# A change to a kernel

A Trainium2 kernel in raw Bass. Each change is traced through the code before it is run; then its result is given, and at the end why.

## The inputs

From the reference program:

~~~python
kernel_name = 'mk_macaron_d1_jaxref_r8_92c561'
_drawn_inputs = setup_inputs
def setup_inputs(seed: int=0):
    np.random.seed(seed)
    _w = jnp.asarray
    def _L0_attn_setup():
        import jax, jax.numpy as jnp
        import numpy as np
        B, L, D_INNER, N_STATE, DT_RANK = (2, 128, 256, 16, 64)
        key = jax.random.key(seed)
        k0, k1, k2, k3 = jax.random.split(key, 4)
        x = jax.random.normal(k0, (B, L, D_INNER), dtype=jnp.float32)
        W_x = jax.random.normal(k1, (DT_RANK + 2 * N_STATE, D_INNER), dtype=jnp.float32) * 0.02
        W_dt = jax.random.uniform(k2, (D_INNER, DT_RANK), minval=-0.1, maxval=0.1, dtype=jnp.float32)
        inv_dt_min = float(np.log(np.expm1(0.001)))
        inv_dt_max = float(np.log(np.expm1(0.1)))
        b_dt = jax.random.uniform(k3, (D_INNER,), minval=inv_dt_min, maxval=inv_dt_max, dtype=jnp.float32)
        A_log = jnp.log(jnp.broadcast_to(jnp.arange(1, N_STATE + 1, dtype=jnp.float32), (D_INNER, N_STATE)))
        D = jnp.ones((D_INNER,), dtype=jnp.float32)
        return {'x': x, 'W_x': W_x, 'W_dt': W_dt, 'b_dt': b_dt, 'A_log': A_log, 'D': D}
    _L0_attn_in = _L0_attn_setup()
    def _L0_ffn_setup():
        import jax, jax.numpy as jnp
        import numpy as np
        SEQ, BS, D, F, E = (128, 2, 256, 256, 8)
        key = jax.random.key(seed)
        ks = jax.random.split(key, 8)
        s = 0.02
        return {'hidden_states': jax.random.normal(ks[0], (SEQ, BS, D), jnp.float32), 'router_w': jax.random.normal(ks[1], (D, E), jnp.float32) * s, 'gate_w': jax.random.normal(ks[2], (E, D, F), jnp.float32) * s, 'up_w': jax.random.normal(ks[3], (E, D, F), jnp.float32) * s, 'down_w': jax.random.normal(ks[4], (E, F, D), jnp.float32) * s, 'shared_gate_w': jax.random.normal(ks[5], (D, F), jnp.float32) * s, 'shared_up_w': jax.random.normal(ks[6], (D, F), jnp.float32) * s, 'shared_down_w': jax.random.normal(ks[7], (F, D), jnp.float32) * s}
    _L0_ffn_in = _L0_ffn_setup()
    _d = {'L0_attn_x': _L0_attn_in['x'], 'L0_attn_W_x': _L0_attn_in['W_x'], 'L0_attn_W_dt': _L0_attn_in['W_dt'], 'L0_attn_b_dt': _L0_attn_in['b_dt'], 'L0_attn_A_log': _L0_attn_in['A_log'], 'L0_attn_D': _L0_attn_in['D'], 'L0_ffn_router_w': _L0_ffn_in['router_w'], 'L0_ffn_gate_w': _L0_ffn_in['gate_w'], 'L0_ffn_up_w': _L0_ffn_in['up_w'], 'L0_ffn_down_w': _L0_ffn_in['down_w'], 'L0_ffn_shared_gate_w': _L0_ffn_in['shared_gate_w'], 'L0_ffn_shared_up_w': _L0_ffn_in['shared_up_w'], 'L0_ffn_shared_down_w': _L0_ffn_in['shared_down_w']}
    _x0 = _d['L0_attn_x']
    _d['L0_attn_x'] = jax.random.normal(jax.random.fold_in(jax.random.key(seed), 1), (4, 512, 256), dtype=_x0.dtype)
    del _x0
    return _d
def setup_inputs(seed=0):
    import zlib
    import numpy as np
    out = dict(_drawn_inputs(seed))
    spreads = {'L0_attn_D': (1.0, 0.2)}
    factors = {'L0_attn_W_x': 4.722,
     'L0_attn_W_dt': 8.0,
     'L0_attn_b_dt': 7.197,
     'L0_attn_A_log': 6.79,
     'L0_ffn_router_w': 8.0,
     'L0_ffn_gate_w': 8.0,
     'L0_ffn_up_w': 8.0,
     'L0_ffn_down_w': 8.0,
     'L0_ffn_shared_gate_w': 4.54,
     'L0_ffn_shared_up_w': 4.483,
     'L0_ffn_shared_down_w': 4.482}
    for name, (base, spread) in spreads.items():
        noise = np.random.default_rng([zlib.crc32(name.encode()), seed]).standard_normal(out[name].shape)
        drawn = base * np.exp(spread * noise) if base else spread * noise
        out[name] = jnp.asarray(drawn.astype(out[name].dtype))
    for name, factor in factors.items():
        out[name] = (out[name] * factor).astype(out[name].dtype)
    return out
~~~

## The kernel

This version passes the check below. Parts that the changes do not touch are left out, as marked.

~~~python
from contextlib import ExitStack
import concourse.bass as bass
from concourse import mybir
ALU = mybir.AluOpType
ACT = mybir.ActivationFunctionType
AX = mybir.AxisListType
F32 = mybir.dt.float32
BF16 = mybir.dt.bfloat16
I32 = mybir.dt.int32
U32 = mybir.dt.uint32
P = 128
LN_EPS = 1e-5
def macaron_kernel(nc, x, w_xT, w_dtT, b_dt, a_log, d_skip, router_w, gate_w, up_w, down_w,
                   sh_gate_w, sh_up_w, sh_down_w, out):
    BATCH, L, D = x.shape
    E, _, F = gate_w.shape
    R = w_dtT.shape[0]
    N = a_log.shape[1]
    KC = D // P
    LT = L // P
    GT = BATCH * LT
# ... lines 22 to 29 left out
    TILE = [j // 2 + (j % 2) * WHOLE for j in range(NR)]
    WIDE = (D + 2, 2 * D + 4)
    XR = 7
    AHEAD = 3
# ... lines 34 to 41 stand in the diff
    assert D == F == KC * P and L == 512 and GT == 16 and E == 8 and NR == 18 and N == 16
    assert E * (P - 1) + (WHOLE - 1) * P < TOK and (TOK - WHOLE * P + E * (PROWS - 1)) // PROWS <= NQ
    x_rows = x.rearrange("b l d -> (b l) d").rearrange("(t p) d -> p t d", p=P)
    rows = [nc.dram_tensor(f"rows{r}", [TOK, WIDE[r]], F32, kind="Internal").ap() for r in range(RUNS)]
    row_tiles = [t.rearrange("(t p) w -> p t w", p=P) for t in rows]
# ... lines 47 to 52 stand in the diff
        def sb(name, shape, dt=F32):
            return ctx.enter_context(nc.sbuf_tensor(name, shape, dt))
        def sem(name):
            return ctx.enter_context(nc.semaphore(name))
# ... lines 57 to 70 left out
        dtx_t = sb("dtx_t", [P, 2, LT, D])
        ident = sb("ident", [P, P])
        before = sb("before", [P, P], BF16)
# ... lines 74 to 81 left out
        keep = sb("keep", [P, E, GT])
        stats = sb("stats", [P, GT, 6])
        mv = sb("mv", [P, GT, 2])
        var_eps = sb("var_eps", [P, GT])
# ... lines 86 to 98 stand in the diff
        whole_rows = sb("whole_rows", [P, E + 1])
        n_whole = sb("n_whole", [P, E])
        n_parts = sb("n_parts", [P, 3, E])
        parts_upto = sb("parts_upto", [P, E + 1])
        ones_e = sb("ones_e", [P, E])
        shift_e = sb("shift_e", [P, 2, E])
        slot_m = sb("slot_m", [P, 4, E, GT])
# ... lines 106 to 110 left out
        past = slot_m[:, 0:3].rearrange("p c e i -> p (c e i)")[:, 0:(WHOLE + NQ) * E].rearrange("p (j e) -> p j e", e=E)
# ... lines 112 to 121 left out
        dbx_t = sb("dbx_t", [P, TURNS, LT, D])
# ... lines 123 to 128 left out
        gu_of = [c_sb[:, 0:2], c_sb[:, 2:4]] + [dtx_t[:, u].rearrange("p (k a) d -> p k (a d)", k=KC) for u in range(2)] \
# ... lines 130 to 133 left out
        of_place = dbx_t[:, 0].rearrange("p i d -> p (i d)").bitcast(BF16).rearrange("p (i q) -> p i q", i=GT)
        here = dbx_t[:, 2].rearrange("p i d -> p (i d)")[:, 0:GT * NR].rearrange("p (i j) -> p i j", i=GT)
        ids = dbx_t[:, 1].rearrange("p i d -> p (i d)").bitcast(BF16)[:, 0:GT * 2 * NR].rearrange("p (i c j) -> p i c j", i=GT, c=2)
        log_w = tt[:].rearrange("p u a t -> p u (a t)")
        lg_sb = log_w[:, 0]
        proj = th[0:R + 2 * N].rearrange("p u f -> p (u f)")
        d_diag = q_sb[:, 0].rearrange("p (k t) -> p k t", k=KC)
# ... lines 141 to 146 stand in the diff
        T, Y = bank[2], bank[3]
        YA = bank[6:8]
        YS = bank[4:6]
        DBX = (pair[0], pair[2])
# ... lines 151 to 153 left out
        B_T = Y[:, 0:BATCH * LT * N].rearrange("p (b i n) -> p b i n", b=BATCH, i=LT)
        LG = Y.rearrange("p (i b e) -> p b i e", i=LT, b=BATCH)[:, :, :, 0:E]
        RANKS = Y[:, 0:E * GT]
        COUNTS = Y[:, E * GT:2 * E * GT]
        x_in = [sem(f"x_in{b}") for b in range(BATCH)]
        small_in = sem("small_in")
        a_log_in = sem("a_log_in")
        router_in = sem("router_in")
        shared_in = sem("shared_in")
        experts_in = sem("experts_in")
        consts = sem("consts")
        pool_chain = sem("pool_chain")
        dve_chain = sem("dve_chain")
        ln_stats, ln_rstd, ln_xn, ln_tp, ln_xnT = (sem(f"ln_{s}") for s in ("stats", "rstd", "xn", "tp", "xnT"))
        rt_lg, rt_lgc, rt_logits, rt_top, rt_exp, rt_onehot, rt_count, rt_read, rt_expert, rt_score, rt_place, rt_seq, rt_ids = (
            sem(f"rt_{s}") for s in ("lg", "lgc", "logits", "top", "exp", "onehot", "count", "read", "expert", "score", "place",
                                     "seq", "ids"))
        half_gu, half_tanh, half_mul, half_hidden = (sem(f"half_{s}") for s in ("gu", "tanh", "mul", "hidden"))
        sh_gu, sh_tanh, sh_mul, sh_hidden, sh_y, sh_x = (
            sem(f"sh_{s}") for s in ("gu", "tanh", "mul", "hidden", "y", "x"))
        ff_gu, ff_tanh, ff_mul, ff_hidden, ff_tp, ff_tpc, ff_y, ff_yc = (
            sem(f"ff_{s}") for s in ("gu", "tanh", "mul", "hidden", "tp", "tpc", "y", "yc"))
        ff_in = [sem(f"ff_in{u}") for u in range(XR)]
        rest_in = [sem(f"rest_in{u}") for u in range(XR)]
        ff_out = [sem(f"ff_out{u}") for u in range(4)]
        ln_shift = sem("ln_shift")
        wc_gu, wc_dn = sem("wc_gu"), sem("wc_dn")
        xn_out = sem("xn_out")
        rest_out = sem("rest_out")
        table_set = sem("table_set")
        xr_set = sem("xr_set")
        da_zero = sem("da_zero")
        back_in = [sem(f"back_in{b}") for b in range(BATCH)]
        back_x = sem("back_x")
        a_ready = sem("a_ready")
        pj_all, pj_copy, pj_bt, pj_btc, pj_z, pj_abs, pj_max, pj_exp, pj_w, pj_rest, pj_ln, pj_sum, pj_dt, pj_tp, pj_dtx = (
# ... lines 190 to 195 stand in the diff
        sc_last = sem("sc_last")
        def pj_bank(b, k):
            return YA[k] if b == 0 else T
        def turn_bank(c, q):
            return ((T, Y), (T, Y if q < 2 else T), (T, Y if q == GT // 2 - 1 else T))[c][q % 2]
        def shared_banks(r, b, fo):
            return (H[0], H[1]) if fo == 0 else (YS[0], YS[1]) if r == 1 or b in (0, 3) else (T, Y)
        def hidden_rows(r, b):
            return sg_h if (r, b) in ((0, 3), (1, 0)) else sh_h[:, b % 2]
# ... lines 205 to 211 stand in the diff
        def last_one(s):
            return s == STATES - 1
        def seq(b):
            return slice((b % 2) * L, (b % 2 + 1) * L)
# ... lines 216 to 227 left out
        def _(sp):
            def rows_of(b):
                return slice(b * LT, (b + 1) * LT)
            for b in range(BATCH):
                sp.dma_start(x_sb[:, rows_of(b), :], x_rows[:, rows_of(b), :]).then_inc(x_in[b], 16)
                if b == 0:
                    sp.dma_start(w_rt[:, :, 0:E], router_w.rearrange("(k p) e -> p k e", p=P)).then_inc(router_in, 16)
            sp.dma_start(w_gu[:, :, SHARED, 0:F], sh_gate_w.rearrange("(k p) f -> p k f", p=P)).then_inc(shared_in, 16)
            sp.dma_start(w_gu[:, :, SHARED, F:], sh_up_w.rearrange("(k p) f -> p k f", p=P)).then_inc(shared_in, 16)
            sp.dma_start(w_dn[:, :, SHARED, :], sh_down_w.rearrange("(k p) f -> p k f", p=P)).then_inc(shared_in, 16)
            for k in range(KC):
                for w, lo in ((gate_w, 0), (up_w, F)):
                    sp.dma_start(w_gu[:, k, 0:E, lo:lo + F],
                                 w[:, k * P:(k + 1) * P, :].rearrange("e p f -> p e f")).then_inc(experts_in, 16)
            sp.dma_start(w_x[:], w_xT.rearrange("(k p) r -> p k r", p=P)).then_inc(small_in, 16)
            sp.dma_start(w_dt[:], w_dtT).then_inc(small_in, 16)
            sp.dma_start(b_sb[:], b_dt).then_inc(small_in, 16)
            sp.dma_start(d_sb[:], d_skip).then_inc(small_in, 16)
            sp.dma_start(a_in[:], a_log.rearrange("(k p) n -> p k n", p=P)).then_inc(a_log_in, 16)
            def xn_rows(r):
                sp.wait_ge(rt_score, r + 1)
                for b in range(BATCH):
                    sp.dma_start(row_tiles[r][:, rows_of(b), 0:D + 2], xn_no[:, rows_of(b), :]).then_inc(xn_out, 16)
            def rest_rows(b):
                sp.wait_ge(sh_x, GT // 2 + LT // 2 * (b + 1))
                sp.dma_start(row_tiles[1][:, rows_of(b), D + 2:2 * D + 2], x_sb[:, rows_of(b), :]).then_inc(rest_out, 16)
            def rows_out(b):
                sp.wait_ge(pj_copy, b + 1)
                sp.dma_start(c_dram[b], proj[R + N:]).then_inc(c_rows, 16)
            def c_load(s):
                if s % N == 0:
                    sp.wait_ge(c_rows, 16 * (s // N + 1))
# ... lines 260 to 265 stand in the diff
                             down_w[:, k * P:(k + 1) * P, :].rearrange("e p f -> p e f")).then_inc(experts_in, 16)
# ... lines 267 to 281 stand in the diff
            for u in range(4):
                sp.wait_ge(ff_out[u], 16 * uses(u) * RUNS)
        @block.gpsimd
        def _(pool):
            chain = [0]
            def link(ins):
                chain[0] += 1
                ins.then_inc(pool_chain, 1)
                pool.wait_ge(pool_chain, chain[0])
            nc.gpsimd.memset(ident[:], 0.0)
# ... lines 292 to 295 left out
            nc.gpsimd.memset(keep[:], 1.0)
# ... lines 297 to 304 left out
            link(nc.gpsimd.iota(part_no[:], [[0, 1]], base=0, channel_multiplier=1, allow_small_or_imprecise_dtypes=True))
            nc.gpsimd.affine_select(out=ident[:], in_=ident[:], compare_op=ALU.not_equal, fill=1.0, base=0,
# ... lines 307 to 309 left out
            nc.gpsimd.memset(keep[:, :, 0:1], 0.0).then_inc(consts, 1)
            nc.gpsimd.memset(xr, 0.0).then_inc(xr_set, 1)
            def rstd_of(c, b):
                tiles = slice(b * LT, (b + 1) * LT)
                pool.wait_ge(ln_stats, BATCH * c + b + 1)
                link(nc.gpsimd.tensor_scalar(var_eps[:, tiles], mv[:, tiles, 1], 1.0, LN_EPS, ALU.mult, ALU.add))
                nc.gpsimd.tensor_tensor(rstd[:, tiles], var_eps[:, tiles], neg_half[:], ALU.pow).then_inc(ln_rstd, 1)
            def shift(b):
                tiles = slice(b * LT, (b + 1) * LT)
                pool.wait_ge(ln_rstd, BATCH * 2 + b + 1)
                link(nc.gpsimd.tensor_tensor(mean_rstd[:], mv[:, tiles, 0], rstd[:, tiles], ALU.mult))
                nc.gpsimd.tensor_scalar(mean_rstd[:], mean_rstd[:], -1.0, None, ALU.mult).then_inc(ln_shift, 1)
            def normalise(c, b, tiles=range(LT)):
# ... lines 323 to 325 left out
                for i in (LT * b + t for t in tiles):
                    nc.gpsimd.tensor_scalar(xn[:, i], x_sb[:, i, :], mv[:, i, 0:1], rstd[:, i:i + 1],
                                            ALU.subtract, ALU.mult).then_inc(ln_xn, 1)
            def experts(r):
                rows_back = (token_out, out_flat)[r]
                def gather(j, lo, hi, source, done, row):
                    u = j % XR
                    nc.gpsimd.indirect_dma_start(
                        out=xr[:, u, lo:hi], out_offset=None, in_=source,
                        in_offset=bass.IndirectOffsetOnAxis(ap=row, axis=0),
# ... lines 336 to 340 left out
                else:
                    pool.wait_ge(sc_h, STATES)
                for j in range(XR):
                    gather(j, 0, WIDE[0], (rows[0], half_rows)[r], ff_in, (row_token, row_half[:, 0])[r][:, TILE[j]:TILE[j] + 1])
                if r == 1:
# ... lines 346 to 351 stand in the diff
                        out=rows_back, out_offset=bass.IndirectOffsetOnAxis(ap=row_token[:, TILE[j]:TILE[j] + 1], axis=0),
                        in_=y_sb[:, j % 4, :], in_offset=None, bounds_check=TOK - 1, oob_is_err=False).then_inc(ff_out[j % 4], 16)
                    if j + XR < NR:
                        gather(j + XR, 0, WIDE[r], rows[r], ff_in, row_token[:, TILE[j + XR]:TILE[j + XR] + 1])
# ... lines 356 to 359 left out
            def combine(b):
# ... lines 361 to 363 left out
                nc.gpsimd.tensor_tensor(x_sb[:, tiles], xn[:, tiles], x_sb[:, tiles], ALU.add).then_inc(back_x, 1)
            def scan(b):
                for n in range(N):
# ... lines 367 to 373 left out
                    nc.gpsimd.tensor_tensor(gs[:, s % 2], hs[:, s % RING], c_sb[:, s % RING].unsqueeze(1).to_broadcast([P, KC, L]),
                                            ALU.mult).then_inc(sc_g, 1)
# ... lines 376 to 393 left out
            for k in range(KC):
                nc.gpsimd.tensor_scalar(d_diag[:, k, :], ident[:], d_sb[:, k:k + 1], None, ALU.mult).then_inc(consts, 1)
# ... lines 396 to 404 left out
        def _(act):
            def ln_copy(c, q):
# ... lines 407 to 409 left out
                nc.scalar.activation(dst, src, ACT.Copy).then_inc(ln_xnT, 1)
# ... lines 411 to 413 left out
            def shared_tanh(r, b, fo):
# ... lines 415 to 418 left out
                nc.scalar.activation(sh_th[:, u % 2], shared_banks(r, b, fo)[0], ACT.Tanh, scale=0.5).then_inc(sh_tanh, 1)
            def tanh_piece(p):
# ... lines 421 to 425 left out
                nc.scalar.activation(th[:, 0], T[:, 0:L // 2], ACT.Tanh, scale=0.5).then_inc((half_tanh, sh_tanh)[h], 1)
            def routed(r):
                def tanh(j):
# ... lines 429 to 431 left out
                    nc.scalar.activation(th[:, j % 2], H[j % 2][:, 0:F], ACT.Tanh, scale=xr[:, j % XR, D:D + 1]).then_inc(ff_tanh, 1)
                def copy(j, lo=0, hi=4):
                    act.wait_ge(ff_tp, (NR + 2) * r + j + 2)
                    nc.scalar.activation(tt[:, (j + 1) % 2, lo:hi], T[:, lo * P:hi * P].rearrange("p (a t) -> p a t", t=P),
                                         ACT.Copy).then_inc(ff_tpc, 1)
                def part_dn(i, g):
# ... lines 438 to 440 left out
                    nc.scalar.activation(dn_part(i, g), w_dn[:, :, bass.ds(e, 1), :].squeeze(2), ACT.Copy).then_inc(wc_dn, 1)
# ... lines 442 to 451 left out
            def route_copy(r):
                act.wait_ge(rt_lg, r + 1)
                nc.scalar.activation(lg_sb, LG_T, ACT.Copy).then_inc(rt_lgc, 1)
            def route(r):
                act.wait_ge(rt_top, r + 1)
                nc.scalar.activation(score[:, 0], top[:], ACT.Exp, scale=-1.0).then_inc(rt_exp, 1)
            def project_copy(b):
# ... lines 459 to 462 left out
                nc.scalar.activation(proj, pj_bank(b, 0)[0:R + 2 * N, :], ACT.Copy).then_inc(pj_copy, 1)
# ... lines 464 to 469 left out
            def project_exp(b):
                act.wait_ge(pj_abs, KC * (b + 1))
                nc.scalar.activation(w_exp[:], w_exp[:], ACT.Exp, scale=-1.0).then_inc(pj_exp, 1)
# ... lines 473 to 477 left out
            def decay(s):
                if s >= RING:
                    act.wait_ge(sc_h, s - RING + 1)
                for k in range(KC):
                    nc.scalar.activation(da[:, s % RING, k, 1:L], dt_sb[:, k, seq(s // N)][:, 1:L], ACT.Exp,
                                         scale=a_neg[:, k, s % N:s % N + 1]).then_inc(sc_da, 1)
# ... lines 484 to 497 stand in the diff
                    act.wait_ge(ln_shift, 1)
                t = LT * b + i
                nc.scalar.activation(xn[:, t], x_sb[:, t, :], ACT.Identity, bias=mean_rstd[:, i:i + 1],
                                     scale=rstd[:, t:t + 1]).then_inc(ln_xn, 1)
# ... lines 502 to 506 left out
            def scan(b):
                more = b + 1 < BATCH
                for n in range(N):
# ... lines 510 to 515 left out
                    if N * b + n + AHEAD < STATES:
                        ahead(N * b + n + AHEAD)
                    if not more and n - 1 in PIECES:
                        tanh_piece(PIECES.index(n - 1))
# ... lines 520 to 551 left out
            nc.scalar.activation(a_neg[:], a_exp[:], ACT.Copy, scale=-1.0).then_inc(a_ready, 1)
# ... lines 553 to 582 left out
        def _(pe):
            def warm(to, times):
                for _ in range(times):
                    nc.tensor.matmul(to[:, 0:P], ident[:], ident[:], start=True, stop=True)
            def ln_transposes(c, q):
                pe.wait_ge(ln_xn, GT * c + 2 * q + 2)
                if c == 2:
# ... lines 590 to 592 left out
                    if q == GT // 2 - 1:
                        pe.wait_ge(sc_dve, states_by("dve", STATES))
                    pe.wait_ge(pj_dtx, 2 * min(q // 2 + 3, BATCH))
# ... lines 596 to 625 left out
            def count(r):
                pe.wait_ge(rt_onehot, r + 1)
                flat = onehot[:].rearrange("p e i -> p (e i)")
                nc.tensor.matmul(RANKS, before[:], flat, start=True, stop=True)
                nc.tensor.matmul(COUNTS, ones[:], flat, start=True, stop=True).then_inc(rt_count, 1)
# ... lines 631 to 637 left out
            def shared_down(r, b, halves=(0, 1)):
# ... lines 639 to 641 left out
                if (r, b) == (0, 2):
                    pe.wait_ge(ff_yc, NR)
                if (r, b) == (0, 3):
                    pe.wait_ge(pj_dtx, 2)
# ... lines 646 to 656 left out
            def shared_gate_up(r, b, fo, halves=(0, 1)):
# ... lines 658 to 661 left out
                elif (r, b) == (1, 1):
                    pe.wait_ge(sc_h, STATES - 1 + fo)
# ... lines 664 to 667 left out
                elif (r, b, fo) == (0, 2, 1):
                    pe.wait_ge(ff_yc, NR)
# ... lines 670 to 690 left out
            def routed(r):
# ... lines 692 to 709 left out
                def turn(j):
                    if j >= 0:
                        pe.wait_ge(ff_tpc, (NR + 2) * r + j + 1)
                    if j >= 1:
                        pe.wait_ge(ff_hidden, NR * r + j)
                        for k in range(KC):
                            last = nc.tensor.transpose(T[:, k * P:(k + 1) * P], h_sb[:, (j - 1) % 2, k * P:(k + 1) * P], ident[:])
                    if j + 1 < NR:
                        u = (j + 1) % XR
                        pe.wait_ge(ff_in[u], 16 * (xr_uses(u) * r + (j + 1) // XR + 1))
                        for k in range(KC):
                            last = nc.tensor.transpose(T[:, (2 + k) * P:(3 + k) * P], xr[:, u, k * P:(k + 1) * P], ident[:])
                    last.then_inc(ff_tp, 1)
                def down(j):
                    i, mixed = divmod(j, 2)
# ... lines 725 to 728 left out
                    if j >= 2:
                        pe.wait_ge(ff_yc, NR * r + j - 1)
                    elif j == 1:
                        pe.wait_ge(sh_x, (4, GT)[r])
                    for k in range(KC):
                        w = w_dn[:, k, bass.ds(e, 1), :].squeeze(1)
# ... lines 735 to 759 left out
            def project(b):
                lo = b * L
                pe.wait_ge(ln_xnT, GT // 2 + 2 * b + 2)
                if b > 0:
                    pe.wait_ge(ln_xnT, (GT // 2 + 6, GT // 2 + 6, GT + 2)[b - 1])
                    pe.wait_ge(pj_dtx, 2 * b)
                for k in range(KC):
                    mm = nc.tensor.matmul(pj_bank(b, 0)[0:R + 2 * N, :], w_x[:, k, :], xnT[:, k, lo:lo + L], start=(k == 0), stop=(k == KC - 1))
                mm.then_inc(pj_all, 1)
            def project_bt(b):
# ... lines 770 to 772 left out
                else:
                    pe.wait_ge(sc_dve, states_by("dve", N * (b - 1) + 4 + 3))
                for i in range(LT):
                    mm = nc.tensor.transpose(B_T[:, b, i, :], proj[R:R + N, i * P:(i + 1) * P], ident[R:R + N, R:R + N])
                mm.then_inc(pj_bt, 1)
# ... lines 778 to 784 left out
            def turn_dt(b, h):
                pe.wait_ge(pj_dt, KC * (b + 1))
                if b > 0 and h > 0:
                    pe.wait_ge(pj_dtx, 2 * b + h)
                dst = YA[h] if b == 0 else T
                for i in range(2):
                    for k in range(KC):
                        lo = (b % 2) * L + (2 * h + i) * P
                        mm = nc.tensor.transpose(dst[:, (i * KC + k) * P:(i * KC + k + 1) * P], dt_sb[:, k, lo:lo + P], ident[:])
                mm.then_inc(pj_tp, 1)
            def turn_dbx(s):
                if s >= 2:
                    pe.wait_ge(sc_h, s - 1)
                elif s == 0:
# ... lines 799 to 809 stand in the diff
                    pe.wait_ge(sh_x, GT // 2)
                elif s % N == 0:
                    pe.wait_ge(sc_x, KC * (s // N))
                if not last_one(s):
                    pe.wait_ge(sc_g, s + 1)
                for k in range(KC):
# ... lines 816 to 818 left out
                    for i in range(LT):
                        mm = nc.tensor.matmul(YA[k][:, i * P:(i + 1) * P], products[:, k, i * P:(i + 1) * P], ident[:],
                                              start=(s % N == 0 and i == 0), stop=(s % N == N - 1), is_transpose=True, skip_group_check=True)
                mm.then_inc(sc_tp, 1)
# ... lines 823 to 829 left out
            def scan(b):
                more = b + 1 < BATCH
                for n in range(N):
# ... lines 833 to 835 left out
                    if s + 2 < STATES:
# ... lines 837 to 842 left out
                    if s > 0:
                        add(s - 1)
                    if not more and n in PIECES:
                        shared_piece(PIECES.index(n))
# ... lines 847 to 906 left out
            add(STATES - 1)
# ... lines 908 to 926 left out
        def _(dve):
            chain = [0]
            def link(ins):
                chain[0] += 1
                ins.then_inc(dve_chain, 1)
                dve.wait_ge(dve_chain, chain[0])
            def stats_of(c, b):
                for i in range(LT * b, LT * (b + 1)):
                    last = nc.vector.bn_stats(stats[:, i], x_sb[:, i, :])
                link(last)
# ... lines 937 to 939 left out
            def normalise(c, b):
                dve.wait_ge(ln_stats, BATCH * c + b + 1)
                dve.wait_ge(ln_rstd, BATCH * c + b + 1)
                for i in range(LT * b, LT * (b + 1)):
                    nc.vector.tensor_scalar(xn[:, i], x_sb[:, i, :], mv[:, i, 0:1], rstd[:, i:i + 1],
                                            ALU.subtract, ALU.mult).then_inc(ln_xn, 1)
            def shared_hidden(r, b, fo):
# ... lines 947 to 949 left out
                nc.vector.scalar_tensor_tensor(out=sh_q[:, fo], in0=sh_th[:, fo], scalar=1.0, in1=gate,
                                               op0=ALU.add, op1=ALU.mult).then_inc(sh_mul, 1)
                dve.wait_ge(sh_mul, u + 1)
                nc.vector.tensor_tensor(hidden_rows(r, b)[:, fo], sh_q[:, fo], up, ALU.mult).then_inc(sh_hidden, 1)
            def hidden_piece(p):
                fo, part, n, h = piece(p)
                dve.wait_ge((half_tanh, sh_tanh)[h], n)
                nc.vector.scalar_tensor_tensor(out=th[:, 1], in0=th[:, 0], scalar=1.0, in1=T[:, 0:L // 2],
                                               op0=ALU.add, op1=ALU.mult).then_inc((half_mul, sh_mul)[h], 1)
                dve.wait_ge((half_mul, sh_mul)[h], n)
                nc.vector.tensor_tensor(hidden_rows(1, 0)[:, fo, part], th[:, 1], T[:, L // 2:],
                                        ALU.mult).then_inc((half_hidden, sh_hidden)[h], 1)
            def route(r):
# ... lines 963 to 974 stand in the diff
                link(nc.vector.tensor_scalar(score[:, 1], score[:, 0], 1.0, None, ALU.add))
                link(nc.vector.reciprocal(score[:, 2], score[:, 1]))
                nc.vector.tensor_scalar(xn_no[:, :, D], score[:, 2], 0.5, None, ALU.mult)
                nc.vector.scalar_tensor_tensor(out=xn_no[:, :, D + 1], in0=score[:, 2], scalar=0.25, in1=score[:, 2],
                                               op0=ALU.mult, op1=ALU.mult).then_inc(rt_score, 1)
# ... lines 980 to 993 stand in the diff
                nc.vector.tensor_scalar(whole_rows[:], whole_upto[:], float(P), None, ALU.mult)
                link(nc.vector.scalar_tensor_tensor(out=n_parts[:, 1], in0=n_whole[:], scalar=-float(PARTS), in1=n_parts[:, 0],
                                                    op0=ALU.mult, op1=ALU.add))
                link(nc.vector.tensor_scalar(n_parts[:, 2], n_parts[:, 1], 1.5 * 2.0 ** 23, -1.5 * 2.0 ** 23, ALU.add, ALU.add))
                nc.vector.tensor_scalar(shift_e[:, 0], whole_rows[:, 1:], -1.0, float(WHOLE * P), ALU.mult, ALU.add)
                nc.vector.tensor_tensor(slot_m[:, 2], slot_m[:, 1], whole_rows[:, 0:E].unsqueeze(2).to_broadcast([P, E, GT]), ALU.add)
# ... lines 1000 to 1007 stand in the diff
                if r == 1:
                    shared_result(1, 0)
                    shared_hidden(1, 2, 0)
                link(nc.vector.tensor_scalar(place[:, 0], slot_f[:], 1.0 / P, -(P / 2 - 0.5) / P, ALU.mult, ALU.add))
                link(nc.vector.tensor_scalar(place[:, 1], place[:, 0], 1.5 * 2.0 ** 23, -1.5 * 2.0 ** 23, ALU.add, ALU.add))
                link(nc.vector.scalar_tensor_tensor(out=place[:, 2], in0=place[:, 1], scalar=-float(P), in1=slot_f[:],
                                                    op0=ALU.mult, op1=ALU.add))
                link(nc.vector.tensor_tensor(here, tile_no[:, 0:NR].unsqueeze(1).to_broadcast([P, GT, NR]),
                                             place[:, 1].unsqueeze(2).to_broadcast([P, GT, NR]), ALU.is_equal))
                nc.vector.tensor_tensor(ids[:, :, 0], here, tile_one[:].unsqueeze(2).to_broadcast([P, GT, NR]), ALU.mult)
                nc.vector.tensor_scalar(ids[:, :, 1], here, part_no[:, 0:1], None, ALU.mult)
                for half in range(2):
                    some = slice(half * GT // 2, (half + 1) * GT // 2)
                    nc.vector.tensor_tensor(of_place[:, some], col_no[:].unsqueeze(1).to_broadcast([P, GT // 2, P]),
                                            place[:, 2, some].unsqueeze(2).to_broadcast([P, GT // 2, P]),
                                            ALU.is_equal).then_inc(rt_place, 1)
            def tile_experts(r):
                nc.vector.tensor_tensor(past[:, 0:WHOLE], whole_upto[:, 1:].unsqueeze(1).to_broadcast([P, WHOLE, E]),
                                        tile_no[:, 0:WHOLE].unsqueeze(2).to_broadcast([P, WHOLE, E]), ALU.is_le)
                link(nc.vector.tensor_tensor(past[:, WHOLE:], parts_upto[:, 1:].unsqueeze(1).to_broadcast([P, NQ, E]),
                                             tile_no[:].unsqueeze(2).to_broadcast([P, NQ, E]), ALU.is_le))
                link(nc.vector.tensor_reduce(expert_f[:], past, AX.X, ALU.add))
                nc.vector.tensor_scalar(expert[:], expert_f[:], float(E - 1), None, ALU.min).then_inc(rt_expert, 1)
            def row_ids(r):
                dve.wait_ge(rt_seq, r + 1)
                link(nc.vector.tensor_scalar(row_f[:, 0], SEQ[r][:, 0], float(P), -float(P), ALU.mult, ALU.add))
                link(nc.vector.tensor_tensor(row_f[:, 1], row_f[:, 0], SEQ[r][:, 1], ALU.add))
                link(nc.vector.tensor_scalar(row_f[:, 0], row_f[:, 1], 0.0, float(2 * TOK), ALU.is_lt, ALU.mult))
                if r == 0:
                    nc.vector.tensor_tensor(row_token[:], row_f[:, 1], row_f[:, 0], ALU.add).then_inc(rt_ids, 1)
                else:
                    link(nc.vector.tensor_tensor(row_f[:, 1], row_f[:, 1], row_f[:, 0], ALU.add))
                    for h in range(2):
                        nc.vector.tensor_scalar(row_half[:, h], row_f[:, 1], 2.0, float(h), ALU.mult, ALU.add)
                    nc.vector.tensor_copy(row_token[:], row_f[:, 1]).then_inc(rt_ids, 1)
            def shared_result(r, b, halves=(0, 1)):
                for q in (2 * b + h for h in halves):
                    dve.wait_ge(sh_y, (GT // 2) * r + q + 1)
                    rows = x_sb[:, 2 * q:2 * q + 2]
                    nc.vector.scalar_tensor_tensor(out=rows, in0=shared_out(r, q).rearrange("p (i d) -> p i d", i=2), scalar=0.25,
                                                   in1=rows, op0=ALU.mult, op1=ALU.add).then_inc(sh_x, 1)
            def part_gu(r, i, g):
# ... lines 1050 to 1054 left out
                nc.vector.tensor_copy(gu_part(i, g), w_gu[:, :, bass.ds(e, 1), :].squeeze(2)).then_inc(wc_gu, 1)
# ... lines 1056 to 1061 left out
            def routed(r):
                def hidden(j):
                    u = j % 2
                    dve.wait_ge(ff_tanh, NR * r + j + 1)
                    nc.vector.scalar_tensor_tensor(out=q_sb[:, u], in0=th[:, u], scalar=1.0, in1=H[u][:, 0:F],
                                                   op0=ALU.add, op1=ALU.mult).then_inc(ff_mul, 1)
# ... lines 1068 to 1070 left out
                    nc.vector.tensor_tensor(h_sb[:, u], q_sb[:, u], H[u][:, F:], ALU.mult).then_inc(ff_hidden, 1)
                def result(j):
# ... lines 1073 to 1078 left out
                    if r == 0:
                        nc.vector.tensor_scalar(y_sb[:, u], YR[j % 2][:, 0:D], xr[:, j % XR, D + 1:D + 2], None,
                                                ALU.mult).then_inc(ff_yc, 1)
                    else:
                        nc.vector.scalar_tensor_tensor(out=y_sb[:, u], in0=YR[j % 2][:, 0:D], scalar=xr[:, j % XR, D + 1:D + 2],
                                                       in1=xr[:, j % XR, D + 2:2 * D + 2], op0=ALU.mult, op1=ALU.add).then_inc(ff_yc, 1)
# ... lines 1085 to 1092 left out
            def combine(b):
# ... lines 1094 to 1096 left out
                nc.vector.tensor_tensor(x_sb[:, tiles], xn[:, tiles], x_sb[:, tiles], ALU.add).then_inc(back_x, 1)
            def project_bt(b):
                dve.wait_ge(pj_bt, b + 1)
                nc.vector.tensor_copy(b_t[:, b], B_T[:, b]).then_inc(pj_btc, 1)
            def project_w(b, k):
# ... lines 1102 to 1106 left out
                nc.vector.tensor_scalar(pj_bank(b, k), w_exp[:, k], 1.0, -1.0, ALU.add, ALU.add).then_inc(pj_w, 1)
                dve.wait_ge(pj_w, KC * b + k + 1)
                nc.vector.tensor_tensor(pj_bank(b, k), w_exp[:, k], pj_bank(b, k), ALU.subtract).then_inc(pj_rest, 1)
            def project_dt(b, k):
                dve.wait_ge(pj_ln, b + 1)
                dve.wait_ge(pj_rest, KC * b + k + 1)
                nc.vector.tensor_tensor(pj_bank(b, k), log_w[:, k], pj_bank(b, k), ALU.add).then_inc(pj_sum, 1)
                dve.wait_ge(pj_sum, KC * b + k + 1)
                nc.vector.tensor_tensor(dt_sb[:, k, seq(b)], pj_bank(b, k), dt_sb[:, k, seq(b)], ALU.add).then_inc(pj_dt, 1)
            def project_dtx(b, h):
                dve.wait_ge(pj_tp, 2 * b + h + 1)
                src = (YA[h] if b == 0 else T).rearrange("p (i d) -> p i d", i=2)
                nc.vector.tensor_tensor(dtx_t[:, b % 2, 2 * h:2 * h + 2, :], src, xn[:, LT * b + 2 * h:LT * b + 2 * h + 2, :],
                                        ALU.mult).then_inc(pj_dtx, 1)
# ... lines 1121 to 1133 stand in the diff
                for n in range(N):
                    s = N * b + n
                    if s + 2 < STATES:
                        outer(s + 2)
                    dve.wait_ge(sc_dbx, s + 1)
# ... lines 1139 to 1143 left out
                    flat = "p k t -> p (k t)"
                    nc.vector.tensor_tensor_scan(hs[:, s % RING].rearrange(flat), da[:, s % RING].rearrange(flat),
                                                 DBX[s % 2][:, :, :].rearrange(flat), 0.0, ALU.mult, ALU.add).then_inc(sc_h, 1)
# ... lines 1147 to 1151 left out
                    if not more and n - 2 in PIECES:
                        hidden_piece(PIECES.index(n - 2))
# ... lines 1154 to 1167 left out
            def last_product():
                dve.wait_ge(sc_h, STATES)
                dve.wait_ge(c_in[(STATES - 1) % RING], 16 * ((STATES - 1) // RING + 1))
                dve.wait_ge(sc_dbx, STATES)
                for k in range(KC):
                    nc.vector.tensor_tensor(last[:, k], hs[:, (STATES - 1) % RING, k], c_sb[:, (STATES - 1) % RING],
                                            ALU.mult).then_inc(sc_last, 1)
            def add_y(b):
                dve.wait_ge(sc_tp, N * (b + 1))
                for k in range(KC):
                    rows = x_sb[:, b * LT:(b + 1) * LT, k * P:(k + 1) * P]
                    nc.vector.tensor_tensor(rows, rows, YA[k].rearrange("p (i d) -> p i d", i=LT), ALU.add).then_inc(sc_x, 1)
# ... lines 1180 to 1264 left out
~~~

## The check

Each version is built for the chip and then run in the instruction-level simulator with its race detector on. The run must end, and the outputs must be finite and agree with the reference within bounds. A version can fail by a data race, a semaphore race, a deadlock, NaN or inf, wrong values, a read of memory that it has not written, or a refusal by the build. The simulator fills memory that was never written with NaN and refuses most reads of bytes that still belong to an earlier tile.

## Change 1, to the kernel above

~~~diff
--- before.py
+++ after.py
@@ -34,8 +34,11 @@
     RING = 4
     TURNS = 3
     STATES = BATCH * N
-    BY_DVE = (((2, 2, 2, 1, 1, 2, 2, 2, 1, 2, 1, 1, 0, 1, 0, 1),) + ((1, 1, 2, 1, 1, 2, 2, 2, 0, 0, 0, 1, 0, 1, 0, 1),) * 2
-              + ((1, 1, 2, 1, 1, 1, 1, 0, 1, 1, 1, 0, 1, 1, 1, 1),))
+    BY_DVE = ((2, 2, 2, 1) + (0,) * 12,) + ((1, 1, 1, 1) + (0,) * 12,) * 3
+    DIAG = (4, 6, 8, 10, 12, 14)
+    DIAGS = 2
+    BY_PE = [s for s in range(STATES) if s % N in DIAG]
+    PLAIN = [s for s in range(STATES) if s % N not in DIAG]
     DRAINS = (9,)
     PIECES = (0, 3, 6, 12)
     SHARED = E
@@ -47,6 +50,7 @@
     half_rows = rows[1].rearrange("t (h w) -> (t h) w", h=2)
     token_out = nc.dram_tensor("token_out", [TOK, D], F32, kind="Internal").ap()
     c_dram = nc.dram_tensor("c_dram", [BATCH, N, L], F32, kind="Internal").ap()
+    diag_dram = nc.dram_tensor("diag_dram", [2, len(DIAG), P, LT, P], F32, kind="Internal").ap()
     out_flat = out.rearrange("b l d -> (b l) d")
     token_out_tiles = token_out.rearrange("(t p) d -> p t d", p=P)
     with ExitStack() as ctx:
@@ -86,13 +90,12 @@
         rstd = sb("rstd", [P, GT])
         mean_rstd = sb("mean_rstd", [P, LT])
         top = sb("top", [P, GT])
-        is_top = sb("is_top", [P, GT, E])
-        cand = sb("cand", [P, GT, E])
+        routing = sb("routing", [P, 4, GT * E])
+        is_top, cand = (routing[:, i].rearrange("p (i e) -> p i e", e=E) for i in range(2))
         first = sb("first", [P, GT])
         onehot = sb("onehot", [P, E, GT], BF16)
         score = sb("score", [P, 3, GT])
-        upto = sb("upto", [P, E, GT])
-        over = sb("over", [P, E, GT])
+        upto, over = (routing[:, i].rearrange("p (e i) -> p e i", e=E) for i in range(2, 4))
         n_full = sb("n_full", [P, E])
         full_upto = sb("full_upto", [P, E])
         whole_upto = sb("whole_upto", [P, E + 1])
@@ -141,6 +144,8 @@
         b_t = h_sb[:, 0].rearrange("p (b i n) -> p b i n", b=BATCH, i=LT)
         sg_h = y_sb[:].rearrange("p a d -> p (a d)").rearrange("p (k t) -> p k t", k=KC)
         last = dbx_t[:, 1].rearrange("p i d -> p (i d)").rearrange("p (k t) -> p k t", k=KC)
+        diag = [routing, slot_m[:].rearrange("p c e i -> p c (e i)")]
+        zeros = dbx_t[:, 2].rearrange("p i d -> p (i d)").rearrange("p (j x) -> p j x", j=2)
         pair = [ctx.enter_context(nc.psum_tensor(f"bank{2 * i}", [P, 2, 512], F32)) for i in range(4)]
         bank = [pair[i // 2][:, i % 2, :] for i in range(8)]
         H = bank[0:2]
@@ -190,6 +195,8 @@
             sem(f"pj_{s}") for s in ("all", "copy", "bt", "btc", "z", "abs", "max", "exp", "w", "rest", "ln", "sum", "dt", "tp",
                                      "dtx"))
         c_rows = sem("c_rows")
+        zero_set, diag_zero, diag_b = sem("zero_set"), sem("diag_zero"), sem("diag_b")
+        diag_in = [sem(f"diag_in{u}") for u in range(DIAGS)]
         c_in = [sem(f"c_in{u}") for u in range(RING)]
         sc_da, sc_act, sc_dve, sc_dbx, sc_h, sc_g, sc_tp, sc_x = (
             sem(f"sc_{s}") for s in ("da", "act", "dve", "dbx", "h", "g", "tp", "x"))
@@ -205,7 +212,11 @@
         def shared_out(r, q):
             return YA[q % 2] if r == 1 or q // 2 in (1, 3) else YS[q % 2]
         def states_by(engine, s):
-            return sum(engine in (("dve",) if v else ()) + (("act",) if v < LT else ()) for v in sum(BY_DVE, ())[0:s])
+            return sum({"dve": BY_DVE[t // N][t % N] > 0, "act": BY_DVE[t // N][t % N] < LT}[engine] for t in PLAIN if t < s)
+        def plain_buffer(s):
+            return dbx_t[:, PLAIN.index(s) % TURNS]
+        def turned_before(s):
+            return PLAIN[PLAIN.index(s) - TURNS] + 1 if PLAIN.index(s) >= TURNS else 0
         def piece(p):
             fo, h = divmod(p, 2)
             return fo, slice(h * L // 2, (h + 1) * L // 2), (2 * BATCH if h else 0) + fo + 1, h
@@ -260,6 +271,28 @@
                 if s >= RING:
                     sp.wait_ge(sc_g, s - RING + 1)
                 sp.dma_start(c_sb[:, s % RING, :], c_dram[s // N, s % N:s % N + 1, :].to_broadcast([P, L])).then_inc(c_in[s % RING], 16)
+            def diag_clear(u):
+                for j in range(0, len(DIAG), 2):
+                    sp.wait_ge(ff_yc, 6 + 5 * u + j)
+                    sp.dma_start(diag_dram[u, j:j + 2].rearrange("j p i q -> p j (i q)"), zeros).then_inc(diag_zero, 16)
+            def diag_write(b, j):
+                sp.wait_ge(pj_btc, b + 1)
+                if j == 0 and b < 2:
+                    sp.wait_ge(diag_zero, 16 * len(DIAG))
+                if j == 0 and b >= 2:
+                    last_load(len(DIAG) * (b - 1) - 1)
+                tile = diag_dram[b % 2, j]
+                sp.dma_start(bass.AP(tensor=tile.tensor, offset=tile.offset, ap=[[LT * P + 1, P], [P, LT], [1, 1]]),
+                             b_t[:, b, :, DIAG[j]:DIAG[j] + 1], allow_slow_non_contiguous=True).then_inc(diag_b, 16)
+            def last_load(c):
+                for t in range(DIAGS):
+                    sp.wait_ge(diag_in[(c - t) % DIAGS], 16 * ((c - t) // DIAGS + 1))
+            def diag_load(c):
+                b, j = divmod(c, len(DIAG))
+                sp.wait_ge(diag_b, 16 * (c + 1))
+                if c >= DIAGS:
+                    sp.wait_ge(sc_dbx, BY_PE[c - DIAGS] + 1)
+                sp.dma_start(diag[c % DIAGS][:], diag_dram[b % 2, j]).then_inc(diag_in[c % DIAGS], 16)
             xn_rows(0)
             for k in range(KC):
                 sp.dma_start(w_dn[:, k, 0:E, :],
@@ -267,15 +300,26 @@
             sp.wait_ge(ff_out[0], 16 * 2)
             sp.dma_start(row_tiles[1][:, :, D + 2:], xn_no[:]).then_inc(table_set, 16)
             sp.wait_ge(table_set, 16)
+            sp.wait_ge(zero_set, 1)
+            for u in range(2):
+                diag_clear(u)
             for u in range(4):
                 sp.wait_ge(ff_out[u], 16 * uses(u))
             for b in range(BATCH):
                 sp.dma_start(xn[:, rows_of(b), :], token_out_tiles[:, rows_of(b), :]).then_inc(back_in[b], 16)
             rows_out(0)
+            AT = [max(t - 1, 4) for t in BY_PE]
             for s in range(STATES):
+                if s in AT:
+                    diag_load(AT.index(s))
                 c_load(s)
+                if s == 3:
+                    for j in range(len(DIAG)):
+                        diag_write(0, j)
                 if s % N == 5 and s + N < STATES:
                     rows_out(s // N + 1)
+                if s % N >= 10 and s + N < STATES:
+                    diag_write(s // N + 1, s % N - 10)
             xn_rows(1)
             for b in range(BATCH):
                 rest_rows(b)
@@ -346,6 +390,8 @@
                     pool.wait_ge(rest_out, 16 * BATCH)
                     for j in range(XR):
                         gather(j, WIDE[0], WIDE[1], half_rows, rest_in, row_half[:, 1, TILE[j]:TILE[j] + 1])
+                if r == 0:
+                    nc.gpsimd.memset(zeros, 0.0).then_inc(zero_set, 1)
                 for j in range(NR):
                     pool.wait_ge(ff_yc, NR * r + j + 1)
                     nc.gpsimd.indirect_dma_start(
@@ -484,14 +530,16 @@
             def outer(s):
                 b, n = divmod(s, N)
                 mine = LT - BY_DVE[b][n]
-                if mine == 0:
+                if s not in PLAIN or mine == 0:
                     return
-                if s >= TURNS:
-                    act.wait_ge(sc_dbx, s - TURNS + 1)
+                if s == 0:
+                    act.wait_ge(diag_zero, 16 * len(DIAG))
+                if turned_before(s):
+                    act.wait_ge(sc_dbx, turned_before(s))
                 act.wait_ge(pj_btc, b + 1)
                 act.wait_ge(pj_dtx, 2 * b + (mine + 1) // 2)
                 for i in range(mine):
-                    step = nc.scalar.activation(dbx_t[:, s % TURNS, i, :], dtx_t[:, b % 2, i, :], ACT.Copy, scale=b_t[:, b, i, n:n + 1])
+                    step = nc.scalar.activation(plain_buffer(s)[:, i, :], dtx_t[:, b % 2, i, :], ACT.Copy, scale=b_t[:, b, i, n:n + 1])
                 step.then_inc(sc_act, 1)
             def normalise(b, i):
                 if i == 0:
@@ -799,11 +847,20 @@
                     pe.wait_ge(sh_hidden, 7)
                 else:
                     pe.wait_ge(sh_hidden, 8)
-                pe.wait_ge(sc_act, states_by("act", s + 1))
-                pe.wait_ge(sc_dve, states_by("dve", s + 1))
-                for k in range(KC):
-                    for i in range(LT):
-                        mm = nc.tensor.transpose(DBX[s % 2][:, k, i * P:(i + 1) * P], dbx_t[:, s % TURNS, i, k * P:(k + 1) * P], ident[:])
+                if s in PLAIN:
+                    pe.wait_ge(sc_act, states_by("act", s + 1))
+                    pe.wait_ge(sc_dve, states_by("dve", s + 1))
+                    for k in range(KC):
+                        for i in range(LT):
+                            mm = nc.tensor.transpose(DBX[s % 2][:, k, i * P:(i + 1) * P], plain_buffer(s)[:, i, k * P:(k + 1) * P], ident[:])
+                else:
+                    c = BY_PE.index(s)
+                    pe.wait_ge(pj_dtx, 2 * (s // N + 1))
+                    pe.wait_ge(diag_in[c % DIAGS], 16 * (c // DIAGS + 1))
+                    for k in range(KC):
+                        for i in range(LT):
+                            mm = nc.tensor.matmul(DBX[s % 2][:, k, i * P:(i + 1) * P], dtx_t[:, s // N % 2, i, k * P:(k + 1) * P],
+                                                  diag[c % DIAGS][:, i, :], start=True, stop=True)
                 mm.then_inc(sc_dbx, 1)
             def add(s):
                 if s == 0:
@@ -963,12 +1020,12 @@
                 dve.wait_ge(rt_logits, r + 1)
                 nc.vector.tensor_reduce(top[:].rearrange("p (b i) -> p b i", b=BATCH), LG, AX.X, ALU.max).then_inc(rt_top, 1)
                 dve.wait_ge(rt_top, r + 1)
-                link(nc.vector.tensor_tensor(is_top[:].rearrange("p (b i) e -> p b i e", b=BATCH), LG,
+                link(nc.vector.tensor_tensor(is_top.rearrange("p (b i) e -> p b i e", b=BATCH), LG,
                                              top[:].rearrange("p (b i) -> p b i", b=BATCH).unsqueeze(3).to_broadcast([P, BATCH, LT, E]),
                                              ALU.is_equal))
                 e_row = e_less[:].unsqueeze(1).to_broadcast([P, GT, E])
-                link(nc.vector.tensor_tensor(cand[:], is_top[:], e_row, ALU.mult))
-                link(nc.vector.tensor_reduce(first[:], cand[:], AX.X, ALU.min))
+                link(nc.vector.tensor_tensor(cand, is_top, e_row, ALU.mult))
+                link(nc.vector.tensor_reduce(first[:], cand, AX.X, ALU.min))
                 nc.vector.tensor_tensor(onehot[:], e_less[:].unsqueeze(2).to_broadcast([P, E, GT]),
                                         first[:].unsqueeze(1).to_broadcast([P, E, GT]), ALU.is_equal).then_inc(rt_onehot, 1)
                 dve.wait_ge(rt_exp, r + 1)
@@ -980,14 +1037,14 @@
                 dve.wait_ge(rt_count, r + 1)
                 RANK, COUNT = (t.rearrange("p (e i) -> p e i", e=E) for t in (RANKS, COUNTS))
                 flat = "p e i -> p (e i)"
-                link(nc.vector.tensor_tensor_scan(upto[:].rearrange(flat), keep[:].rearrange(flat),
+                link(nc.vector.tensor_tensor_scan(upto.rearrange(flat), keep[:].rearrange(flat),
                                                   COUNT.rearrange(flat), 0.0, ALU.mult, ALU.add))
-                nc.vector.tensor_tensor(slot_m[:, 0], upto[:], COUNT, ALU.subtract)
-                link(nc.vector.tensor_tensor(over[:], upto[:, :, GT - 1:GT].to_broadcast([P, E, GT]),
+                nc.vector.tensor_tensor(slot_m[:, 0], upto, COUNT, ALU.subtract)
+                link(nc.vector.tensor_tensor(over, upto[:, :, GT - 1:GT].to_broadcast([P, E, GT]),
                                              tile_last[:].unsqueeze(1).to_broadcast([P, E, GT]), ALU.is_ge))
                 nc.vector.tensor_tensor(slot_m[:, 1], slot_m[:, 0], RANK, ALU.add).then_inc(rt_read, 1)
                 nc.vector.tensor_scalar(n_parts[:, 0], upto[:, :, GT - 1], 1.0 / PROWS, (PROWS - 1) / (2.0 * PROWS), ALU.mult, ALU.add)
-                link(nc.vector.tensor_reduce(n_full[:], over[:], AX.X, ALU.add))
+                link(nc.vector.tensor_reduce(n_full[:], over, AX.X, ALU.add))
                 link(nc.vector.tensor_tensor_scan(full_upto[:], ones_e[:], n_full[:], 0.0, ALU.mult, ALU.add))
                 link(nc.vector.tensor_scalar(whole_upto[:, 1:], full_upto[:], float(WHOLE), None, ALU.min))
                 link(nc.vector.tensor_tensor(n_whole[:], whole_upto[:, 1:], whole_upto[:, 0:E], ALU.subtract))
@@ -1000,8 +1057,8 @@
                 link(nc.vector.tensor_tensor_scan(parts_upto[:, 1:], ones_e[:], n_parts[:, 2], 0.0, ALU.mult, ALU.add))
                 nc.vector.scalar_tensor_tensor(out=shift_e[:, 1], in0=parts_upto[:, 0:E], scalar=float(PROWS), in1=shift_e[:, 0],
                                                op0=ALU.mult, op1=ALU.add)
-                link(nc.vector.tensor_tensor(over[:], slot_m[:, 2], whole_rows[:, 1:].unsqueeze(2).to_broadcast([P, E, GT]), ALU.is_ge))
-                link(nc.vector.tensor_tensor(slot_m[:, 0], over[:], shift_e[:, 1].unsqueeze(2).to_broadcast([P, E, GT]), ALU.mult))
+                link(nc.vector.tensor_tensor(over, slot_m[:, 2], whole_rows[:, 1:].unsqueeze(2).to_broadcast([P, E, GT]), ALU.is_ge))
+                link(nc.vector.tensor_tensor(slot_m[:, 0], over, shift_e[:, 1].unsqueeze(2).to_broadcast([P, E, GT]), ALU.mult))
                 link(nc.vector.tensor_tensor(slot_m[:, 1], slot_m[:, 0], slot_m[:, 2], ALU.add))
                 link(nc.vector.tensor_tensor(slot_m[:, 3], slot_m[:, 1], onehot[:], ALU.mult))
                 link(nc.vector.tensor_reduce(slot_f[:], slot_m[:, 3].rearrange("p e i -> p i e"), AX.X, ALU.add))
@@ -1121,13 +1178,15 @@
             def outer(s):
                 b, n = divmod(s, N)
                 mine = BY_DVE[b][n]
-                if mine == 0:
+                if s not in PLAIN or mine == 0:
                     return
-                if s >= TURNS:
-                    dve.wait_ge(sc_dbx, s - TURNS + 1)
+                if s == 0:
+                    dve.wait_ge(diag_zero, 16 * len(DIAG))
+                if turned_before(s):
+                    dve.wait_ge(sc_dbx, turned_before(s))
                 if n == 0:
                     dve.wait_ge(pj_dtx, 2 * (b + 1))
-                nc.vector.tensor_tensor(dbx_t[:, s % TURNS, LT - mine:, :], dtx_t[:, b % 2, LT - mine:, :],
+                nc.vector.tensor_tensor(plain_buffer(s)[:, LT - mine:, :], dtx_t[:, b % 2, LT - mine:, :],
                                         B_T[:, b, LT - mine:, n:n + 1].to_broadcast([P, mine, D]), ALU.mult).then_inc(sc_dve, 1)
             def scan(b):
                 more = b + 1 < BATCH
~~~

### Trace

1. Hunks in order:
- Constants: `BY_DVE` keeps non-zero entries only at n = 0..3. `DIAG` = 4,6,8,10,12,14, `DIAGS` = 2, and `BY_PE`/`PLAIN` split the states.
- `diag_dram` [2,6,128,4,128] is new.
- `routing` [P,4,128] holds `is_top`, `cand`, `upto`, `over`.
- `diag` is `routing` and `slot_m`; `zeros` is `dbx_t[:, 2]`.
- New semaphores: `zero_set`, `diag_zero`, `diag_b`, `diag_in[0..1]`.
- `states_by`, `plain_buffer` and `turned_before` count over PLAIN.
- SP gains `diag_clear`, `diag_write`, `diag_load` and their places before and in the state loop.
- Pool gains the memset of `zeros`.
- ACT and DVE `outer` skip diagonal states and use the PLAIN ring.
- PE `turn_dbx` gains a matmul branch.
- DVE `route` and the slot code use the new views.

2. Space and shapes. The four separate routing tensors were 128 fp32 each, 2048 bytes per partition in total; `routing` is 4*128*4 = 2048 bytes. There is no growth. `diag[c % 2][:]` is [P,4,128] for both members, the same as `diag_dram[b % 2, j]`. `zeros` is [P,2,512], and `diag_dram[u, j:j+2]` rearranged is [P,2,512]. These match.

3. Clearing. `diag_clear(0)` waits `ff_yc` 6, 8, 10 and `diag_clear(1)` waits 11, 13, 15; one pass of `routed` reaches 18. Six DMAs add 96 to `diag_zero`, and every wait asks `16 * len(DIAG)` = 96. Does a mixed count matter here? No, 96 is the full total, so all six have landed. The memset completes before the clears through `zero_set`.

4. Reuse of `zeros`. State 0 on ACT has mine = 2 and on DVE has mine = 2, so both meet the wait `diag_zero` 96 before any later `outer` writes `dbx_t[:, 2]`. `here` also lives there; the DVE reads it for `ids` before `rt_ids`. The Pool's wait before the first gather is in left-out lines. Other aliases in lines 130 to 133 are also left out and cannot be judged.

5. PLAIN ring. PLAIN starts 0,1,2,3,5,7,9,11,13,15,16. State 3 takes slot 0 and waits `sc_dbx` 1. State 5 takes slot 1 and waits for state 1, value 2. State 16 has index 10, slot 1, and its predecessor at index 7 is state 11, so the wait is 12. All 40 plain states give ACT an increment, and 16 give DVE one. For s = 5 PE waits `sc_act` 5 and `sc_dve` 4: five plain states for ACT, four for DVE. The counts agree.

6. Does moving DVE out of n > 3 break `project_bt`? Its wait `states_by("dve", N * (b - 1) + 4 + 3)` becomes 4 for b = 1, the last B_T read of batch 0. The PE write to Y then follows every such read. This closes.

7. The matmul branch. `dtx_t[:, ., i, k*P:...]` is [token, d] and `diag[:, i, :]` is [token, token]. The product transposed is dtx[t,d]*B[t], as before. Both operands are fp32 in SBUF and the output is 128 columns inside one bank. `start=True` on four slices clears bits, not data, by the Trainium skill's PSUM page, and nothing accumulates. `pj_dtx` 2*(batch+1) covers both halves. Overwriting `dtx_t[:, b % 2]` two batches later follows DVE scans that waited on `sc_dbx`.

8. The diagonal address. Element (p,i,p) sits at p*512 + i*128 + p, which is `[[LT * P + 1, P], [P, LT]]`. The last is 127*513 + 384 = 65535, within 65536. The source is `b_t[:, b, :, n:n+1]`, guarded by `pj_btc`. Whether `allow_slow_non_contiguous` is accepted is not something the printed lines settle.

9. Buffer reuse on load. `diag_load(2)` at s = 7 waits `sc_dbx` >= 5, the matmul of state 4. For b = 2, `last_load(5)` waits `diag_in[1]` >= 48 and `diag_in[0]` >= 48, so batch 0's six loads are done before their DRAM tiles change. Each `diag_in` has one load in flight, since the next needs the matmul that consumed the previous one. These close.

10. Does `diag_b` identify a particular write? At s == 3 SP runs `for j in range(len(DIAG)): diag_write(0, j)`. With `pj_btc` and `diag_zero` met, six DMAs go out with no wait between them, each `.then_inc(diag_b, 16)`. At s = 4, `AT[0]` = max(3,4) = 4, so `diag_load(0)` runs `sp.wait_ge(diag_b, 16 * (c + 1))`, i.e. 16, with up to 96 units in flight. The only SP wait in between is inside `c_load(3)`, on `c_rows`, which does not wait for the diagonal writes.

11. Could queue order rescue this? All six are issued from SP. The Trainium skill, DMA: Bandwidth & Descriptors, says completion is not FIFO per issuing engine, and that two DMAs in flight sharing a semaphore can let a wait pass on the later DMA's early engine completions. Each engine posts its own +1, so 16 can be eight engines twice. `diag_load(0)` may then read `diag_dram[0, 0]` with part of its diagonal still zero. The wait can be met by different increments.

12. Middle and last trips. At s = 5 `diag_load(1)` asks 32 of a possible 96. In s = 10..15 six writes for batch 1 are issued, spaced by `c_load` waits on `sc_g` but not by any wait on their own completion. At s = 19 `diag_load(6)` asks 112 with writes up to 192 already issued. Loads 1..5 only asked up to 96, so nothing proves write 6 landed alone. The last load, c = 23, asks 384, the full total, and is sound. Per-slot semaphores such as `c_in[s % RING]` avoid exactly this pattern; `diag_b` does not.

13. Deadlock check. SP reaches s = 10 with C rows loaded through state 10, and `diag_write(1, 0)` needs `pj_btc` 2. The exact call place of `project_bt` is left out. Its printed wait concerns states before 7, well behind s = 10. No cycle appears in the printed lines.

14. Weighing. Arithmetic, ring counts, space and buffer reuse hold. The fault met first is `diag_load(0)` waiting for 16 on a semaphore that six unordered DMAs raise together. It also leaves the DRAM read unordered with its write, but the root is an ambiguous wait, present in the structure on every schedule. The forecast is a semaphore race on `diag_b`.

Verdict before the run: it fails with a semaphore race (chance of passing: 12 in 100).

### Result

The version failed with a semaphore race.

~~~text
SemaphoreRace: SP (I-121) waits for semaphore $198 diag_b >= 16, which can be met by SP (I-109) (incremented it to 16) and also by SP (I-119) (incremented it to 96): on hardware the wait may pass after either.
~~~

## Trying a fix

Steps 10 to 12 found this. The message's wait for 16 is `diag_load(0)`; SP I-109 and I-119, reaching 16 and 96, are the first and sixth `diag_write`. Giving each write in flight its own semaphore cures it; one per `j` keeps the schedule of loads and writes.

~~~diff
--- before.py
+++ after.py
@@ -196,5 +196,6 @@
                                      "dtx"))
         c_rows = sem("c_rows")
-        zero_set, diag_zero, diag_b = sem("zero_set"), sem("diag_zero"), sem("diag_b")
+        zero_set, diag_zero = sem("zero_set"), sem("diag_zero")
+        diag_b = [sem(f"diag_b{j}") for j in range(len(DIAG))]
         diag_in = [sem(f"diag_in{u}") for u in range(DIAGS)]
         c_in = [sem(f"c_in{u}") for u in range(RING)]
@@ -284,5 +285,5 @@
                 tile = diag_dram[b % 2, j]
                 sp.dma_start(bass.AP(tensor=tile.tensor, offset=tile.offset, ap=[[LT * P + 1, P], [P, LT], [1, 1]]),
-                             b_t[:, b, :, DIAG[j]:DIAG[j] + 1], allow_slow_non_contiguous=True).then_inc(diag_b, 16)
+                             b_t[:, b, :, DIAG[j]:DIAG[j] + 1], allow_slow_non_contiguous=True).then_inc(diag_b[j], 16)
             def last_load(c):
                 for t in range(DIAGS):
@@ -290,5 +291,5 @@
             def diag_load(c):
                 b, j = divmod(c, len(DIAG))
-                sp.wait_ge(diag_b, 16 * (c + 1))
+                sp.wait_ge(diag_b[j], 16 * (b + 1))
                 if c >= DIAGS:
                     sp.wait_ge(sc_dbx, BY_PE[c - DIAGS] + 1)
~~~

Loads of a batch are issued at n = 4, 5, 7, 9, 11, 13 and the next batch's writes at n = 10 to 15. So SP has waited for write (b, j) before it issues (b + 1, j), and `diag_b[j]` never has two increments in flight. Five more semaphores should fit: `diag_b` had number 198 of 256. The remaining risk is a hidden race on the aliases of `dbx_t` or `dtx_t`, whose other users are partly left out. Chance of passing: 72 in 100.

The patched version passed the check.

The pass confirms one semaphore per `j` and, in this run, finds no race on the aliases that the forecast feared; the patched version was not run on a chip. The patch cures the fault and gives up no overlap, only five more semaphores. "Loads of a batch are issued at n = 4, 5, 7, 9, 11, 13" is true of batch 0; in later batches the first is at n = 3, still before n = 10.

## Why change 1 failed

The rule is that of the Trainium skill's page DMA: Bandwidth & Descriptors: each engine's increment counts on its own, so a count that is lower than what the DMAs in flight can add does not tell which of them landed. An increment that the wait does not count is safe when it is ordered after the wait, or after the increments that the wait counts; the later diagonal writes were ordered after neither. The kernel before the change had no diagonal writes; its `c_rows` was safe because SP waits for one batch's rows before issuing the next.

A chip could be harmed too (not run). `diag_load(0)` could read `diag_dram[0, 0]` with diagonal entries still zero.

The trace in hindsight. The forecast was right. Steps 10 and 11 decided it.

One detail of step 10 is false: "The only SP wait in between is inside `c_load(3)`, on `c_rows`". `c_load(3)` runs before the six writes, and with s = 3 it meets neither `s % N == 0` nor `s >= RING`, so it waits on nothing. At s = 4 `diag_load(0)` precedes `c_load(4)`. No other SP wait separates the last write from the wait for 16.

Step 7's claim about overwriting `dtx_t` and step 13's about deadlock rested on left-out lines; the patched version ran to its end without a race or a deadlock. The build also accepted the non-contiguous write that step 8 left open.

To carry over. When a change issues several DMAs on one semaphore and then waits for a partial count, check that every DMA which the count leaves out raises the semaphore only after the wait, or only after the DMAs that the count includes have raised it. Otherwise the count does not tell which write landed, even when one engine issues them all. A wait for the full total of all the DMAs issued, as on `diag_zero`, is sound with several in flight.
